# A change to a kernel

A Trainium2 kernel in raw Bass. Each change is traced through the code before it is run; then its result is given, and at the end why.

## The inputs

From the reference program:

~~~python
kernel_name = 'mk_vit_tower_cls_d2_tok_img768_r4_c0331a'
~~~

The reference program's inputs, by name, type and shape:

~~~text
x: float32 [4, 3, 64, 64]
cls_tok: float32 [1, 1, 192]
L0_tok_W0: float32 [64, 48]
L0_tok_b0: float32 [64]
L0_tok_W1: float32 [64, 192]
L0_tok_b1: float32 [64]
L0_tok_W2: float32 [64, 768]
L0_tok_b2: float32 [64]
L0_tok_Wf: float32 [192, 192]
L0_tok_bf: float32 [192]
L0_tok_idx0: int32 [4096]
L0_tok_idx1: int32 [1024]
L0_tok_idx2: int32 [256]
L0_attn_sc_token: float32 [1, 196, 192]
L0_attn_W_qkv: float32 [192, 576]
L0_attn_W_proj: float32 [192, 192]
L0_attn_b_proj: float32 [192]
L0_ffn_phi: float32 [192, 32, 32]
L0_ffn_scale: float32 [1]
L0_ffn_w1: float32 [32, 192, 768]
L0_ffn_b1: float32 [32, 768]
L0_ffn_w2: float32 [32, 768, 192]
L0_ffn_b2: float32 [32, 192]
L1_attn_w_in: float32 [576, 192]
L1_attn_b_in: float32 [576]
L1_attn_w_sf: float32 [576, 3]
L1_attn_b_sf: float32 [576]
L1_attn_h: float32 [48, 512]
L1_attn_norm_w: float32 [192]
L1_attn_w_out: float32 [192, 192]
L1_attn_b_out: float32 [192]
L1_ffn_router_w: float32 [192, 8]
L1_ffn_wi: float32 [8, 192, 768]
L1_ffn_wo: float32 [8, 768, 192]
~~~

## The kernel

This version passes the check below. Parts that the changes do not touch are left out, as marked.

~~~python
from contextlib import ExitStack
import concourse.bass as bass
from concourse import mybir
STAGES = 5
P = 128
B = 4
D = 192
DC = 2
DK = D // DC
NP_ = 256
JT = NP_ // P
TAIL = B * JT
NT = TAIL + 1
L = NP_ + 1
QUAD = 32
# ... lines 16 to 23 left out
def bc(ap, axis, n):
    v = ap.unsqueeze(axis)
    return v.broadcast_to([*v.shape[:axis], n, *v.shape[axis + 1:]])
# ... lines 27 to 30 left out
        self.ps = ctx.enter_context(nc.psum_tensor("banks", [P, 8, 512], F32))
# ... lines 32 to 48 left out
    def sb(self, name, shape, dt=F32, ctx=None):
        return (ctx or self.ctx).enter_context(self.nc.sbuf_tensor(name, shape, dt))
    def sem(self, name):
        s = self.nc.alloc_semaphore(name=name)
        if self.in_stage:
            self.stage_sems.append(s)
        return s
# ... lines 56 to 58 left out
class Norm:
# ... lines 60 to 68 left out
    def vector(self, dve, moments_known=False):
# ... lines 70 to 79 left out
        for t in self.order:
            dve.tensor_scalar(k.xn[:, t, :], k.h[:, t, :], k.mv[:, t, 0:1], k.rs[:, t:t + 1],
                              ALU.subtract, ALU.mult).then_inc(self.normed, 1)
# ... lines 83 to 86 left out
    def tensor(self, pe, bank, moments_known=False, ahead=None):
# ... lines 88 to 124 left out
def stage_tok(k, a):
    nc, ps = k.nc, k.ps
    PAIRS_ = B // 2
    with ExitStack() as st:
        def sb(name, shape, dt=F32):
            return k.sb(name, shape, dt, st)
# ... lines 131 to 142 left out
        up = sb("up", [P, NP_])
# ... lines 144 to 356 left out
                for b in range(B):
                    dve.bn_stats(k.stats[:, JT * b, :], k.h[:, JT * b, :]).then_inc(stats, 1)
                dve.wait_ge(cls_in, 16 * B)
                dve.bn_stats(k.stats[:, TAIL, :], k.h[:, TAIL, :]).then_inc(stats, 1)
                dve.wait_ge(hm, 4)
                dve.tensor_copy(k.h[:, JT + 1:3 * JT + 2:2 * JT, :],
                                ps[:, h_bank(1, 1), 0:2 * D].rearrange("q (b d) -> q b d", b=2)).then_inc(hrv, 1)
                dve.wait_ge(hrv, 1)
                for t in (JT + 1, 3 * JT + 1):
                    dve.bn_stats(k.stats[:, t, :], k.h[:, t, :]).then_inc(stats, 1)
                dve.wait_ge(hr, 3)
                for t in (1, 2 * JT + 1):
                    dve.bn_stats(k.stats[:, t, :], k.h[:, t, :]).then_inc(stats, 1)
                dve.wait_ge(stats, NT)
                for t in range(NT):
                    dve.bn_aggr(k.mv[:, t, :], k.stats[:, t, :]).then_inc(moments, 1)
FILL_TOK = 14
HEADS = 12
DH = D // HEADS
HC = 3
HG4 = 4
SC = 196
NK = L + SC
VW = QUAD
K_TILES = ((0, P), (P, P), (2 * P, 99), (2 * P + 98, 99))
V_ROWS = (P, P, 98, 99)
CHUNKS = B * HC
N_ATTN_W = 9 + B
def alloc_attn(k, a, st):
    k.wq = k.sb("wq", [DK, DC, HC * P], F32, st)
    k.wk = k.sb("wk", [DK, DC, HC * P], F32, st)
    k.wv = k.sb("wv", [DK, DC, D], F32, st)
    k.wp = k.sb("wp", [P, HC, D], F32, st)
    k.head_mask = k.sb("head_mask", [P, HC, QUAD], F32, st)
    k.sum_of_row = k.sb("sum_of_row", [P, P], F32, st)
    k.one_row = k.sb("one_row", [P, 1], F32, st)
    k.sct = k.sb("sct", [DK, DC, SC], F32, st)
    k.x2 = k.sb("x2", [DK, DC, B, 98], F32, st)
    k.kt = k.sb("kt", [P, HC, B, NK], F32, st)
    k.vt = k.sb("vt", [P, 3 * B + 1, HEADS * VW], F32, st)
    k.phi_norm = Phi(k, a, lambda name, shape: k.sb(name, shape, F32, st))
    k.s_attn_w = k.sem("attn_weights_loaded")
    k.preload += [(dst, a[n], k.s_attn_w) for dst, n in (
        (k.wq[:, :, :], "wq"), (k.wk[:, :, :], "wk"), (k.wv[:, :, :], "wv"), (k.wp[:, :, :], "wp"),
        (k.head_mask[:, :, :], "head_mask"), (k.sum_of_row[:, :], "sum_of_row"),
        (k.one_row[:, :], "one_row"), (k.sct[:, :, :], "sct"), (k.vt[:, :, :], "vt0"))]
    for b in range(B):
        k.preload += [(k.x2[:, :, b, 1:98], a["sct"][:, :, 0:97], k.s_attn_w)]
def shared_keys(k, pe, ksc_m, v3_m):
    for c in range(HC):
        for d in range(DC):
            mm = pe.matmul(k.ps[:, 1 + c // 2 * 4, c % 2 * 256:c % 2 * 256 + SC], k.wk[:, d, c * P:(c + 1) * P],
                           k.sct[:, d, :], start=d == 0, stop=d == DC - 1)
        mm.then_inc(ksc_m, 1)
    for d in range(DC):
        mm = pe.matmul(k.ps[0:99, 5, 256:256 + D], k.sct[:, d, 97:SC], k.wv[:, d, :],
                       start=d == 0, stop=d == DC - 1)
    mm.then_inc(v3_m, 1)
def copy_shared_keys(k, act, ksc_m, v3_m, ksc_r, v3_r):
    act.wait_ge(ksc_m, HC)
    act.wait_ge(v3_m, 1)
    for c in range(HC):
        src = k.ps[:, 1 + c // 2 * 4, c % 2 * 256:c % 2 * 256 + SC]
        act.activation(k.kt[:, c, :, L:NK], bc(src, 1, B), ACT.Identity, bias=k.one_row[:, 0:1]).then_inc(ksc_r, 1)
    act.activation(k.vt[0:99, 3 * B, :].rearrange("p (h v) -> p h v", v=VW)[:, :, 0:DH],
                   k.ps[0:99, 5, 256:256 + D].rearrange("p (h v) -> p h v", v=DH), ACT.Copy).then_inc(v3_r, 1)
def stage_attn(k, a):
    nc, ps = k.nc, k.ps
    with ExitStack() as st:
        def sb(name, shape, dt=F32):
            return k.sb(name, shape, dt, st)
        xq = sb("xq", [DK, DC, B, L])
        qt = sb("qt", [P, HC, B, L])
        kt, vt = k.kt, k.vt
        qc = sb("qc", [P, HC, B, QUAD])
        nmc = sb("nmc", [P, 1])
        blank = sb("blank_rows", [P, ROW])
        pcr = sb("pcr", [P, NK])
        pct = sb("pct", [P, 4, P])
        nm = sb("nm", [P, 2, JT, P])
# ... lines 437 to 446 stand in the diff
        otc = sb("otc", [P, HC, P])
        norm = Norm(k, "attn", (TAIL, *range(TAIL)))
        zero = k.sem("attn_pads_zero")
        blank_r, blanked = k.sem("attn_blank_rows_ready"), k.sem("attn_sorted_rows_blank")
        xq_r, x2_r = k.sem("attn_xq_ready"), k.sem("attn_x2_ready")
        q_m, k_m, v_m, v2_m = (k.sem(f"attn_{n}_product") for n in ("q", "k", "v", "v2"))
        q_r, k_r, v_r, v2_r = (k.sem(f"attn_{n}_ready") for n in ("q", "k", "v", "v2"))
        qc_r, sc_m, nmc_r, pcr_r, pct_m, pct_r = (
# ... lines 455 to 463 stand in the diff
            k.sem(f"attn_next_{n}") for n in ("stats", "moments", "floor", "squares", "rstd", "normed"))
        with nc.Block() as block:
            @block.sync
            def _(sp):
                sp.wait_ge(blank_r, 2)
                for t in range(ST):
                    sp.dma_start(k.sorted_x[t * P:(t + 1) * P, :], blank[:, :]).then_inc(blanked, 16)
                sp.wait_ge(blanked, 16 * ST)
            @block.gpsimd
            def _(pool):
                norm.gpsimd(pool)
                pool.memset(blank[:, 0:ROW - 1], 0.0).then_inc(blank_r, 1)
# ... lines 476 to 485 stand in the diff
                for n in range(CHUNKS):
                    b, c = n // HC, n % HC
                    for i in range(4):
                        g, t = i % 2 * 2, i // 2 * 2
                        s, kr = 4 * n + i, P if i < 2 else 99
                        if s == 0:
                            pool.wait_ge(pct_r, 2)
                        if n >= 1:
                            pool.wait_ge(pv, 4 * n - 2 if i < 2 else 4 * n)
                        at = QUAD * b + 4 * c + g
                        pool.tensor_copy(pt[0:kr, s % 4, :, :, NP_],
                                         pct[0:kr, t:t + 2, at:at + 2].rearrange("p t g -> p g t")
# ... lines 498 to 511 stand in the diff
                def q_product(b, c, bank):
                    for d in range(DC):
                        mm = pe.matmul(ps[:, bank, 0:L], k.wq[:, d, c * P:(c + 1) * P], xq[:, d, b, :],
                                       start=d == 0, stop=d == DC - 1)
                    mm.then_inc(q_m, 1)
                def k_product(b, c, bank):
                    for d in range(DC):
                        mm = pe.matmul(ps[:, bank, 0:L], k.wk[:, d, c * P:(c + 1) * P], xq[:, d, b, :],
                                       start=d == 0, stop=d == DC - 1)
                    mm.then_inc(k_m, 1)
                def v_product(b, bank):
                    for t in range(JT):
                        for d in range(DC):
                            mm = pe.matmul(ps[:, bank, t * D:(t + 1) * D], xq[:, d, b, t * P:(t + 1) * P],
                                           k.wv[:, d, :], start=d == 0, stop=d == DC - 1)
                    mm.then_inc(v_m, 1)
                def v2_product(b, bank):
                    for d in range(DC):
                        mm = pe.matmul(ps[0:98, bank, 0:D], k.x2[:, d, b, :], k.wv[:, d, :],
                                       start=d == 0, stop=d == DC - 1)
                    mm.then_inc(v2_m, 1)
                pe.wait_ge(x2_r, 1)
                for b in range(B - 1):
                    for c in range(HC):
                        if b > 0:
                            pe.wait_ge(q_r, (b - 1) * HC + c + 1)
                        else:
                            pe.wait_ge(xq_r, 2 + c)
                        q_product(b, c, c)
                    for c in range(HC):
                        if b > 0:
                            pe.wait_ge(k_r, (b - 1) * HC + c + 1)
                        elif c == 0:
                            pe.wait_ge(xq_r, NORM_BANKS)
                        elif c == 2:
                            pe.wait_ge(k.s_phi_unit, 3)
                        k_product(b, c, 3 + c)
                    if b > 0:
                        pe.wait_ge(v_r, b)
                    v_product(b, 6)
                    if b > 0:
                        pe.wait_ge(v2_r, b)
                    v2_product(b, 7)
                def scores(m, q):
                    n, i = m // 4, m % 4
                    b, c, j, g = n // HC, n % HC, i // 2, i % 2 * 2 + q
                    if m >= 1:
                        pe.wait_ge(maxed, 2 * (m - 1) + q + 1)
                    row = slice(QUAD * g, QUAD * (g + 1))
                    pe.matmul(ps[:, q, 0:NK], qt[row, c, b, j * P:(j + 1) * P], kt[row, c, b, :],
                              start=True, stop=True).then_inc(score, 1)
                def max_rows(n):
# ... lines 564 to 569 stand in the diff
                        mm = pe.matmul(ps[:, 7, j * P:(j + 1) * P], nm[:, n % 2, j, :], k.ident[:, :],
                                       start=True, stop=True)
                    mm.then_inc(mrow, 1)
                def scores_t(n, i, u, q):
                    b, c, s, g = n // HC, n % HC, 4 * n + i, i % 2 * 2 + q
                    at, kr = K_TILES[i // 2 * 2 + u]
                    row = slice(QUAD * g, QUAD * (g + 1))
                    return pe.matmul(ps[0:kr, 2 + s % 2 * 2 + q, u * NP_:(u + 1) * NP_],
                                     kt[row, c, b, at:at + kr], qa[row, n % 2, :], start=True, stop=True)
                def both_scores(n, i):
                    s = 4 * n + i
                    ahead = s + 5
                    if ahead < 4 * CHUNKS:
                        scores(ahead, 0)
                    if i == 0:
                        pe.wait_ge(qa_r, n + 1)
                    if s >= 2:
                        pe.wait_ge(exped, s - 1)
                    scores_t(n, i, 0, 0)
                    if ahead < 4 * CHUNKS:
                        scores(ahead, 1)
                    scores_t(n, i, 0, 1)
                    scores_t(n, i, 1, 0)
                    scores_t(n, i, 1, 1).then_inc(scored_t, 1)
                def values(n, t):
                    b, c = n // HC, n % HC
                    s = 4 * n + t // 2 * 2
                    pe.wait_ge(exped, s + 2)
                    pe.wait_ge(cls_in, s + 2)
                    if t == 0 and n >= 1:
                        pe.wait_ge(oc_r, n)
                    if t == 0 and n == 0:
                        pe.wait_ge(pct_r, 2)
                    tile, vr = 3 * b + t if t < 3 else 3 * B, V_ROWS[t]
                    for g in range(HG4):
                        at = (4 * c + g) * VW
# ... lines 606 to 611 stand in the diff
                    for j in range(JT):
                        for c in range(HC):
                            mm = pe.matmul(ps[:, 7, j * D:(j + 1) * D], ot[:, b % 2, c, j * P:(j + 1) * P],
                                           k.wp[:, c, :], start=c == 0, stop=c == HC - 1)
                    mm.then_inc(proj, 1)
                def cls_sums():
                    pe.wait_ge(clso_r, CHUNKS)
                    pe.matmul(ps[:, 6, 0:CHUNKS], k.sum_of_row[:, :],
                              clso[:, :, :].rearrange("p b c -> p (b c)"), start=True, stop=True).then_inc(csum, 1)
                def cls_project():
                    pe.wait_ge(otc_r, 1)
                    for c in range(HC):
                        mm = pe.matmul(ps[:, 5, 0:D], otc[:, c, :], k.wp[:, c, :], start=c == 0, stop=c == HC - 1)
                    mm.then_inc(proj_c, 1)
                LAST = B - 1
                pe.wait_ge(zero, 2)
                pe.wait_ge(q_r, HC * LAST)
                pe.wait_ge(k_r, HC * LAST)
                for q in range(2):
                    scores(0, q)
                q_product(LAST, 0, 2)
                q_product(LAST, 1, 3)
                for q in range(2):
                    scores(1, q)
                q_product(LAST, 2, 4)
                k_product(LAST, 0, 5)
                for q in range(2):
                    scores(2, q)
                pe.wait_ge(q_r, HC * LAST + 2)
                k_product(LAST, 1, 2)
                k_product(LAST, 2, 3)
                for q in range(2):
                    scores(3, q)
                pe.wait_ge(q_r, HC * B)
                v_product(LAST, 4)
                pe.wait_ge(k_r, HC * LAST + 1)
                v2_product(LAST, 5)
                pe.wait_ge(qc_r, 1)
                pe.wait_ge(k_r, HC * B)
                pe.wait_ge(v_r, LAST)
                for c in range(HC):
                    for b in range(B):
                        mm = pe.matmul(ps[QUAD * b:QUAD * (b + 1), 6, 0:NK], qc[:, c, b, :], kt[:, c, b, :],
                                       start=c == 0, stop=c == HC - 1)
                mm.then_inc(sc_m, 1)
                pe.wait_ge(v2_r, LAST)
                max_rows(0)
                for q in range(2):
                    scores(4, q)
                pe.wait_ge(v_r, B)
                pe.wait_ge(v2_r, B)
                keep_busy(k, pe, 2, 3)
                pe.wait_ge(pcr_r, 1)
                for t in range(4):
                    at, kr = K_TILES[t]
                    mm = pe.transpose(ps[0:kr, 6, t * P:(t + 1) * P], pcr[:, at:at + kr], k.ident[:, :])
                mm.then_inc(pct_m, 1)
                for n in range(CHUNKS):
                    for i in range(4):
# ... lines 671 to 676 stand in the diff
                            values(n - 1, i + 2)
                        if i == 0 and n > HC and n % HC == 1:
                            project(n // HC - 1)
# ... lines 680 to 685 stand in the diff
                project(B - 1)
            @block.scalar
            def _(act):
                k.phi_norm.diagonals(act)
                act.wait_ge(norm.turned, 1)
                cls = ps[0:DK, B, 0:2 * P].rearrange("p (c q) -> p c q", c=DC)[:, :, 0:P:QUAD]
                act.activation(xq[:, :, :, NP_], cls, ACT.Copy).then_inc(xq_r, 1)
                act.activation(k.x2[:, :, :, 0], cls, ACT.Copy).then_inc(x2_r, 1)
                for g in range(B):
                    act.wait_ge(norm.turned, 2 * g + 3)
                    act.activation(xq[:, :, g, 0:NP_].rearrange("p c (t q) -> p t c q", t=JT),
                                   ps[0:DK, g, :].rearrange("p (t c q) -> p t c q", t=JT, c=DC),
                                   ACT.Copy).then_inc(xq_r, 1)
                for b in range(B):
                    for c in range(HC):
                        act.wait_ge(q_m, b * HC + c + 1)
                        act.activation(qt[:, c, b, :], ps[:, c if b < B - 1 else 2 + c, 0:L], ACT.Copy,
                                       scale=DH ** -0.5).then_inc(q_r, 1)
                    act.wait_ge(v_m, b + 1)
                    act.activation(
                        vt[:, 3 * b:3 * b + 2, :].rearrange("p t (h v) -> p t h v", v=VW)[:, :, :, 0:DH],
                        ps[:, 6 if b < B - 1 else 4, 0:JT * D].rearrange("p (t h v) -> p t h v", t=JT, v=DH),
                        ACT.Copy).then_inc(v_r, 1)
                act.wait_ge(nmc_r, 1)
                act.activation(pcr[:, :], ps[:, 6, 0:NK], ACT.Exp, bias=nmc[:, 0:1]).then_inc(pcr_r, 1)
                act.wait_ge(pct_m, 1)
                act.activation(pct[:, 0:2, :], ps[:, 6, 0:2 * P].rearrange("p (t q) -> p t q", t=2),
                               ACT.Copy).then_inc(pct_r, 1)
                act.activation(pct[0:99, 2:4, :], ps[0:99, 6, 2 * P:4 * P].rearrange("p (t q) -> p t q", t=2),
                               ACT.Copy).then_inc(pct_r, 1)
                def copy_out(n):
                    act.wait_ge(pv, 4 * n + 4)
                    if n >= 2:
                        act.wait_ge(ot_r, n - 1)
                        act.wait_ge(clso_r, n - 1)
                    act.activation(oc[:, n % 2, :], ps[:, 6, 0:L], ACT.Copy).then_inc(oc_r, 1)
                for n in range(CHUNKS):
                    for i in range(4):
                        s, kr = 4 * n + i, P if i < 2 else 99
                        act.wait_ge(scored_t, s + 1)
                        if n >= 1:
                            act.wait_ge(pv, 4 * n - 2 if i < 2 else 4 * n)
                        at = 2 + s % 2 * 2
                        act.activation(pt[0:kr, s % 4, :, :, 0:NP_],
                                       ps[0:kr, at:at + 2, :].rearrange("p g (t q) -> p g t q", t=2),
                                       ACT.Exp).then_inc(exped, 1)
                        if i == 1 and n >= 1:
                            copy_out(n - 1)
                copy_out(CHUNKS - 1)
            @block.vector
            def _(dve):
                norm.vector(dve, moments_known=True)
                k.phi_norm.scale(dve, 5)
                def copy_k(b, c, bank):
                    dve.wait_ge(k_m, b * HC + c + 1)
                    dve.tensor_scalar(kt[:, c, b, 0:L], ps[:, bank, 0:L], k.one_row[:, 0:1], None,
                                      ALU.add).then_inc(k_r, 1)
                def copy_v2(b, bank):
                    dve.wait_ge(v2_m, b + 1)
                    dve.tensor_copy(
                        vt[0:98, 3 * b + 2, :].rearrange("p (h v) -> p h v", v=VW)[:, :, 0:DH],
                        ps[0:98, bank, 0:D].rearrange("p (h v) -> p h v", v=DH)).then_inc(v2_r, 1)
                for b in range(B - 1):
                    for c in range(HC):
                        copy_k(b, c, 3 + c)
                    copy_v2(b, 7)
                dve.wait_ge(zero, 2)
                def negmax(m):
                    n, j, p = m // 4, m % 4 // 2, m % 2
                    if n >= 2:
                        dve.wait_ge(mrow, n - 1)
                    for q in range(2):
                        dve.wait_ge(score, 2 * m + q + 1)
                        at = QUAD * (2 * p + q) + DH
                        dve.tensor_reduce(nm[:, n % 2, j, at:at + 1], ps[:, q, 0:NK], AXX, ALU.max,
                                          negate=True).then_inc(maxed, 1)
                def less_max(n):
                    dve.wait_ge(mrow, n + 1)
                    dve.tensor_tensor(qa[:, n % 2, :], qt[:, n % HC, n // HC, 0:NP_], ps[:, 7, 0:NP_],
                                      ALU.add).then_inc(qa_r, 1)
                negmax(0)
                negmax(1)
                copy_k(B - 1, 0, 5)
                negmax(2)
                copy_k(B - 1, 1, 2)
                copy_k(B - 1, 2, 3)
                negmax(3)
                dve.wait_ge(q_r, HC * B)
                dve.tensor_tensor(qc[:, :, :, :], bc(k.head_mask[:, :, :], 2, B),
                                  bc(qt[:, :, :, NP_], 3, QUAD), ALU.mult).then_inc(qc_r, 1)
                copy_v2(B - 1, 5)
                dve.wait_ge(sc_m, 1)
# ... lines 778 to 794 stand in the diff
                    dve.tensor_tensor(hh, hh, ps[:, 7, 0:JT * D].rearrange("p (j d) -> p j d", j=JT),
                                      ALU.add).then_inc(h_r, 1)
                for n in range(CHUNKS):
                    for i in range(4):
                        if i == 3 and n + 1 < CHUNKS:
# ... lines 800 to 809 stand in the diff
                            b = n // HC - 1
                            done = slice(JT * b, JT * (b + 1))
                            dve.wait_ge(h_r, b + 1)
                            for t in range(JT * b, JT * (b + 1)):
                                dve.bn_stats(k.stats[:, t, :], k.h[:, t, :]).then_inc(next_stats, 1)
                            for t in range(JT * b, JT * (b + 1)):
                                dve.wait_ge(next_stats, t + 1)
                                dve.bn_aggr(k.mv[:, t, :], k.stats[:, t, :]).then_inc(next_moments, 1)
                            dve.wait_ge(next_moments, JT * (b + 1))
                            dve.tensor_scalar(k.vmin[:, done], k.mv[:, done, 1], L2_TINY, L2_TINY * LN_EPS, ALU.mult,
                                              ALU.add).then_inc(next_floor, 1)
                            dve.wait_ge(next_floor, b + 1)
                            dve.scalar_tensor_tensor(k.vd[:, done], k.mv[:, done, 1], float(D), k.vmin[:, done],
                                                     ALU.mult, ALU.max).then_inc(next_squares, 1)
                        if i == 1 and n > HC and n % HC == 2:
                            b = n // HC - 1
                            dve.wait_ge(next_rstd, b + 1)
# ... lines 827 to 840 stand in the diff
                add_projection(B - 1)
def layout_attn(i):
    import numpy as np
    def rows(w):
        return w.reshape(DC, DK, -1).transpose(1, 0, 2)
    def quarters(w):
        o = np.zeros((D, HEADS, QUAD), w.dtype)
        o[:, :, :DH] = w.reshape(D, HEADS, DH)
        return rows(o.reshape(D, HC * P))
    w = i["L0_attn_W_qkv"]
    wp = np.zeros((HC, HG4, QUAD, D), np.float32)
    wp[:, :, :DH] = i["L0_attn_W_proj"].reshape(HC, HG4, DH, D)
    wp[0, 0, DH] = i["L0_attn_b_proj"]
    mask = np.zeros((P, HC, QUAD), np.float32)
    for h in range(HEADS):
        mask[QUAD * (h % 4):QUAD * (h % 4) + DH, h // 4, h] = 1
    row = np.arange(P)
    sums = (row[:, None] == row[None, :] // QUAD * QUAD + DH).astype(np.float32)
    return {
        "wq": quarters(w[:, 0:D]), "wk": quarters(w[:, D:2 * D]), "wv": rows(w[:, 2 * D:]),
        "wp": wp.reshape(HC, P, D).transpose(1, 0, 2),
        "sct": rows(np.ascontiguousarray(i["L0_attn_sc_token"][0].T)),
        "head_mask": mask, "sum_of_row": sums,
        "vt0": np.broadcast_to((np.arange(HEADS * VW) % VW == DH).astype(np.float32), (P, 3 * B + 1, HEADS * VW)),
        "one_row": (row % QUAD == DH).astype(np.float32).reshape(P, 1),
    }
EX = 32
SL = 32
ES = EX * SL
HID = 768
HJ = HID // P
R = P // SL
EC = EX // R
L2_TINY = 1e-24
SA, SB = P, D - P
HES = ES // 2
PAIR_N = EX // 2
W1N = 3 * HID
W2N = 2 * HJ * D
EARLY1 = 3
EARLY2 = 2
PRING = 4
def alloc_soft(k, a, st):
    k.phi = k.sb("phi", [P, ES + HES], F32, st)
    k.pair_w1 = [k.sb(f"soft_pair_w1_{r}", [P, W1N], F32, st) for r in range(EARLY1)]
    k.pair_w2 = [k.sb(f"soft_pair_w2_{r}", [P, W2N], F32, st) for r in range(EARLY2)]
    k.b1 = k.sb("soft_b1", [P, EX, HJ], F32, st)
    k.scale = k.sb("soft_scale", [P, 1], F32, st)
    k.s_phi = k.sem("soft_phi_loaded")
    k.s_phi_unit = k.sem("soft_phi_unit")
    k.s_w1 = [k.sem(f"soft_w1_loaded{r}") for r in range(PRING)]
    k.s_w2 = [k.sem(f"soft_w2_loaded{r}") for r in range(PRING)]
    k.s_soft = k.sem("soft_small_loaded")
    k.preload += [(k.b1[:, :, :], a["sb1"], k.s_soft)]
    for r in range(EARLY1):
        k.preload_late += [(k.pair_w1[r][:, :], a["spair1"][r], k.s_w1[r])]
    for r in range(EARLY2):
        k.preload_late += [(k.pair_w2[r][:, :], a["spair2"][r], k.s_w2[r])]
class Phi:
    def __init__(self, k, a, sb):
        self.k, self.a = k, a
        self.halves = sb("phi_halves", [P, 2])
        self.ss = sb("phi_ss", [P, EC])
        self.ssm = sb("phi_ss_max", [P, EC])
        self.rn = sb("phi_rnorm", [P, EC])
        self.rs = sb("phi_rnorm_scaled", [P, EC])
        self.diag = sb("phi_diag", [P, EC, P])
        self.halves_r = k.sem("phi_halves_ready")
        self.sq_r, self.ss_m, self.ss_r, self.ssm_r, self.rn_r, self.rs_r, self.diag_r, self.wide_m = (
            k.sem(f"phi_{n}") for n in ("squares", "ss", "ss_copied", "ss_max", "rnorm", "rnorm_scaled",
                                        "diag", "spread"))
    def load(self, sp):
        k = self.k
        sp.dma_start(k.phi[:, :], self.a["phi"]).then_inc(k.s_phi, 16)
        sp.dma_start(k.scale[:, :], self.a["sscale"].broadcast_to([P, 1])).then_inc(k.s_phi, 16)
    def clear(self, pool):
        pool.memset(self.halves[:, :], 0.0).then_inc(self.halves_r, 1)
        pool.wait_ge(self.halves_r, 1)
        for c in range(2):
            pool.memset(self.halves[c * SB:(c + 1) * SB, c:c + 1], 1.0).then_inc(self.halves_r, 1)
# ... lines 921 to 961 left out
    def scale(self, dve, bank):
        k = self.k
        dve.wait_ge(self.wide_m, 1)
        dve.tensor_tensor(k.phi[:, 0:ES], k.phi[:, 0:ES], k.ps[:, bank:bank + 2, :].rearrange("p c n -> p (c n)"),
                          ALU.mult).then_inc(k.s_phi_unit, 1)
        for c in range(2):
            half = slice(c * SB, (c + 1) * SB)
            dve.tensor_tensor(k.phi[half, ES:ES + HES], k.phi[half, ES:ES + HES], k.ps[half, bank + c, :],
                              ALU.mult).then_inc(k.s_phi_unit, 1)
def stage_soft(k, a):
    nc, ps = k.nc, k.ps
# ... lines 973 to 977 left out
def soft_dispatch(k, a, slots, cwt):
    nc, ps = k.nc, k.ps
# ... lines 980 to 985 left out
    with ExitStack() as st:
        def sb(name, shape, dt=F32):
            return k.sb(name, shape, dt, st)
# ... lines 989 to 1017 left out
        with nc.Block() as block:
# ... lines 1019 to 1037 left out
            def _(pool):
# ... lines 1039 to 1041 left out
                for n, t in enumerate(ORDER):
# ... lines 1043 to 1045 left out
                    pool.tensor_tensor(cw[:, n % 2, :].rearrange("p (e s) -> p e s", e=EX),
                                       ex[:, n % EXR, :].rearrange("p (e s) -> p e s", e=EX),
                                       bc(f0[:, t, :], 2, SL), ALU.mult).then_inc(cw_r, 1)
# ... lines 1049 to 1158 left out
            def _(dve):
# ... lines 1160 to 1166 left out
                dve.tensor_scalar(k.vmin[:, late], k.mv[:, late, 1], L2_TINY, L2_TINY * LN_EPS, ALU.mult,
                                  ALU.add).then_inc(vmin_r, 1)
                dve.wait_ge(vmin_r, 1)
                dve.scalar_tensor_tensor(k.vd[:, late], k.mv[:, late, 1], float(D), k.vmin[:, late], ALU.mult,
                                         ALU.max).then_inc(vd_r, 1)
                dve.wait_ge(rstd, 1)
                for t in LATE:
                    dve.tensor_scalar(k.xn[:, t, :], k.h[:, t, :], k.mv[:, t, 0:1], k.rs[:, t:t + 1],
                                      ALU.subtract, ALU.mult).then_inc(normed, 1)
                def shift(n):
# ... lines 1177 to 1183 left out
                    dve.tensor_tensor(ex[:, n % EXR, :].rearrange("p (e s) -> p e s", e=EX), x,
                                      bc(me[:, t, :], 2, SL), ALU.subtract).then_inc(sub, 1)
                    dve.tensor_reduce(ngm[:, t:t + 1], me[:, t, :], AXX, ALU.max,
                                      negate=True).then_inc(ngm_r, 1)
                def weights(n):
# ... lines 1189 to 1194 left out
                    dve.scalar_tensor_tensor(fs[:, t, :], f0[:, t, :], 1.0, se[:, t, :], ALU.mult,
                                             ALU.mult, accum_out=z[:, t:t + 1]).then_inc(fs_r, 1)
                    dve.reciprocal(g[:, t, :], se[:, t, :]).then_inc(g_r, 1)
                    dve.wait_ge(fs_r, n + 1)
                    dve.reciprocal(zi[:, t:t + 1], z[:, t:t + 1]).then_inc(zi_r, 1)
# ... lines 1200 to 1205 left out
                    dve.tensor_tensor(dst.rearrange("p (e s) -> p e s", e=EX), e3,
                                      bc(g[:, t, :], 2, SL), ALU.mult).then_inc(dw_r, 1)
                def copy_slots(m):
# ... lines 1209 to 1216 left out
                    dve.scalar_tensor_tensor(dst, cls.rearrange("p (e s) -> p e s", s=SL), k.xt[:, u // 2, at:at + 1],
                                             ps[:, 6 + m % 2, :].rearrange("p (e s) -> p e s", s=SL),
                                             ALU.mult, ALU.add).then_inc(sl_r, 1)
# ... lines 1220 to 1227 left out
def soft_experts(k, a, slots, cwt):
    nc, ps = k.nc, k.ps
    slots_a, slots_b = slots
    with ExitStack() as st:
# ... lines 1232 to 1246 left out
        with nc.Block() as block:
# ... lines 1248 to 1331 left out
            def _(dve):
# ... lines 1333 to 1352 left out
                def normalize(n, t):
                    dve.wait_ge(next_rstd, n + 1)
                    dve.tensor_scalar(k.xn[:, t, :], k.h[:, t, :], k.mv[:, t, 0:1], k.rs[:, t:t + 1],
                                      ALU.subtract, ALU.mult).then_inc(next_normed, 1)
# ... lines 1357 to 1396 left out
        def sb(name, shape):
            return k.sb(f"hy_{name}", shape, F32, st)
# ... lines 1399 to 1422 left out
def hyena_inputs(k, a, x):
    nc, ps = k.nc, k.ps
    with ExitStack() as st:
        def sb(name, shape, dt=F32):
            return k.sb(name, shape, dt, st)
# ... lines 1428 to 1440 left out
        with nc.Block() as block:
# ... lines 1442 to 1510 left out
            def _(act):
                copy_turned(k, act, x_turned, xt_ready)
                act.wait_ge(pad, 1)
                def bias(q):
                    if q >= 2:
                        act.wait_ge(c2, q - 1)
                    for c in range(3):
                        act.wait_ge(um, 3 * q + c + 1)
                        src = ps[0:DK, 3 * (q % 2) + c, 0:512 if c < 2 else B]
                        dst = u[:, q % 2, 2 * c:2 * c + 2, 3:3 + NP_] if c < 2 else u[:, q % 2, :, 2]
# ... lines 1521 to 1547 left out
            def _(dve):
                dve.wait_ge(w_in, 80)
                dve.wait_ge(pad, 1)
                for q in range(UC):
                    dve.wait_ge(ur, 3 * q + 3)
                    o = uc[:, q - 2, :, :] if q >= 2 else u0[:, q, :, :]
                    dve.tensor_scalar(o, u[:, q % 2, :, 0:L], wsf[:, q, 0:1], bsf[:, q:q + 1],
                                      ALU.mult, ALU.add).then_inc(c0, 1)
                    dve.wait_ge(c0, q + 1)
                    dve.scalar_tensor_tensor(o, u[:, q % 2, :, 1:1 + L], wsf[:, q, 1:2], o, ALU.mult,
                                             ALU.add).then_inc(c1, 1)
                    dve.wait_ge(c1, q + 1)
                    dve.scalar_tensor_tensor(o, u[:, q % 2, :, 2:2 + L], wsf[:, q, 2:3], o, ALU.mult,
                                             ALU.add).then_inc(c2, 1)
def hyena_mix(k, a, x, out):
    nc, ps = k.nc, k.ps
# ... lines 1564 to 1567 left out
    with ExitStack() as st:
        def sb(name, shape, dt=F32):
            return k.sb(name, shape, dt, st)
# ... lines 1571 to 1592 left out
        with nc.Block() as block:
# ... lines 1594 to 1608 left out
            def _(pool):
                def outer(g, s):
                    part = slice(g * GN * CH, (g + 1) * GN * CH)
                    pool.tensor_tensor(
                        kv[:, g % 2, s, :].rearrange("p (n i m) -> p n i m", n=HG, i=CH)
                        .rearrange("p n i (b j) -> p (n i) b j", j=CH),
                        bc(x.x1[:, s, part].rearrange("p (m b) -> p m b", b=B), 3, CH),
                        bc(x.v[:, s, part].rearrange("p (n m) -> p n m", n=HG), 2, CH).rearrange(
                            "p n i (b j) -> p n i b j", j=CH),
                        ALU.mult).then_inc(kv_r, 1)
                k.route.clear(pool)
                pool.memset(zero[:, :], 0.0).then_inc(zeroed, 1)
                pool.tensor_tensor(kvc[:, :].rearrange("p (i b j) -> p i b j", i=CH, b=B),
                                   bc(x.x1c[:, :].rearrange("p (i b) -> p i b", i=CH), 3, CH),
                                   bc(x.vc[:, :].rearrange("p (j b) -> p b j", j=CH), 1, CH),
                                   ALU.mult).then_inc(kvc_r, 1)
                for g in range(NG):
# ... lines 1626 to 1629 left out
                    if g == 1:
                        pool.wait_ge(w_in, 80)
                        pool.tensor_tensor(k.h[:, :, :], k.h[:, :, :], bc(bout[:, :], 1, NT),
# ... lines 1633 to 1732 left out
            def _(dve):
                dve.wait_ge(kvc_r, 1)
                dve.tensor_tensor(kvz[:, :, :, :], bc(x.own[:, :, :], 3, KC),
                                  bc(bc(kvc[:, :], 1, 2), 1, NG), ALU.mult).then_inc(kvz_r, 1)
                for m in range(PAIRS):
# ... lines 1738 to 1743 left out
                    dve.tensor_tensor(prod[:, m % 3, :], ps[:, m % CR, 0:L], x.xrep[:, g % 2, m % GP_, :],
                                      ALU.mult).then_inc(gated, 1)
                dve.wait_ge(ms_m, NG)
                dve.tensor_scalar(mse[:, :], ps[:, MS, 0:NT], 1.0 / D, RMS_EPS, ALU.mult, ALU.add).then_inc(mse_r, 2)
                for c in range(NG):
                    dve.wait_ge(y_r, c + 1)
                    dve.tensor_scalar(yc[:, c, :], tail[:, :], y[:, c, 0:1], None, ALU.mult).then_inc(yc_r, 1)
                dve.wait_ge(rms_r, 1)
                dve.wait_ge(h1, 1)
                def add(tile, col, src):
                    dve.scalar_tensor_tensor(k.route.rows[:, ORDER_R.index(tile), D:2 * D], src, rms[:, col:col + 1],
                                             k.h[:, tile, :], ALU.mult, ALU.add).then_inc(h2, 1)
# ... lines 1756 to 1824 left out
class Route:
    def __init__(self, k, st):
        def sb(name, shape, dt=F32):
            return k.sb(f"route_{name}", shape, dt, st)
        self.k = k
        self.rw = sb("router_w", [DK, DC, SE])
        self.tri = sb("before", [P, P])
# ... lines 1832 to 1863 left out
        def sem(name):
            return k.sem(f"route_{name}")
# ... lines 1866 to 1912 left out
    def center(self, dve):
        lo, hi = GROUPS_R[0]
        dve.wait_ge(self.rstd, 1)
        dve.scalar_tensor_tensor(self.nmr[:, :], self.mv[:, lo:hi, 0], -1.0, self.rs[:, lo:hi], ALU.mult, ALU.mult
                                 ).then_inc(self.nmr_r, 1)
    def normalize(self, dve):
# ... lines 1919 to 1921 left out
        for n in range(lo, hi):
            dve.tensor_scalar(self.rows[:, n, 0:D], self.rows[:, n, D:2 * D], self.mv[:, n, 0:1], self.rs[:, n:n + 1],
                              ALU.subtract, ALU.mult).then_inc(self.normed, 1)
# ... lines 1925 to 1928 left out
    def vector(self, dve):
        k, ps = self.k, self.k.ps
# ... lines 1931 to 1935 left out
        dve.tensor_tensor(self.sh[:, :, :], logits, bc(self.lm[:, :], 2, SE), ALU.subtract).then_inc(self.shifted, 1)
        dve.wait_ge(self.shifted, 1)
        self.routed(dve, dve.scalar_tensor_tensor(self.eqd[:, :, 0:SE], self.sh[:, :, :], 0.0, self.desc[:, :, :],
                                                  ALU.is_equal, ALU.mult))
        self.routed(dve, dve.tensor_reduce(self.first[:, :], self.eqd[:, :, :], AXX, ALU.max))
        dve.tensor_tensor(self.oh[:, :, :], self.eqd[:, :, 0:SE], bc(self.first[:, :], 2, SE),
# ... lines 1942 to 1947 left out
        dve.reciprocal(self.rows[:, :, 2 * D], self.psum[:, :]).then_inc(self.top_r, 1)
        dve.wait_ge(self.total, 1)
        total = ps[:, 5, 0:SE]
        self.routed(dve, dve.tensor_tensor(self.many[:, :, :], bc(total, 2, TOKEN_TILES), self.steps[:, :, :],
                                           ALU.is_gt))
        self.routed(dve, dve.tensor_reduce(self.tiles_of[:, :], self.many[:, :, :], AXX, ALU.add))
        self.routed(dve, dve.tensor_tensor(self.bl[:, :, :], bc(self.tiles_of[:, :], 1, SE), self.lower[:, :, :],
                                           ALU.mult))
        self.routed(dve, dve.tensor_reduce(self.base[:, :], self.bl[:, :, :], AXX, ALU.add))
        dve.wait_ge(self.rank, 1)
        self.routed(dve, dve.tensor_tensor(self.place[:, :, 0:SE],
                                           ps[:, 7, 0:NT * SE].rearrange("p (t e) -> p t e", t=NT),
                                           bc(self.base[:, :], 1, NT), ALU.add))
        self.routed(dve, dve.tensor_tensor(self.place[:, :, 0:SE], self.place[:, :, 0:SE], self.oh[:, :, :], ALU.mult))
        self.routed(dve, dve.tensor_reduce(self.dest[:, :], self.place[:, :, :], AXX, ALU.add))
        dve.tensor_copy(self.desti[:, :], self.dest[:, :]).then_inc(self.dest_r, 1)
        self.routed(dve, dve.scalar_tensor_tensor(self.end[:, :], self.tiles_of[:, :], float(P), self.base[:, :],
                                                  ALU.mult, ALU.add))
        self.routed(dve, dve.tensor_tensor(self.te[:, :, :], self.tile_no[:, :, :], bc(self.end[0:1, :], 1, ST),
# ... lines 1967 to 1984 left out
        k, ps = self.k, self.k.ps
# ... lines 1986 to 2032 left out
        k, ps = self.k, self.k.ps
# ... lines 2034 to 2046 left out
class Tiles:
    def __init__(self, k, out, st):
        def sb(name, shape, dt=F32):
            return k.sb(name, shape, dt, st)
# ... lines 2051 to 2082 left out
        k, ps, route = self.k, self.k.ps, self.k.route
# ... lines 2084 to 2129 left out
        k, ps, route = self.k, self.k.ps, self.k.route
# ... lines 2131 to 2148 left out
    def vector(self, dve):
        k, ps, route = self.k, self.k.ps, self.k.route
# ... lines 2151 to 2154 left out
        def finish(t):
# ... lines 2156 to 2159 left out
            dve.scalar_tensor_tensor(self.ys[:, r, :], ps[:, 5 + r, 0:D], route.xs[t % XRING][:, 2 * D:2 * D + 1],
                                     route.xs[t % XRING][:, D:2 * D], ALU.mult, ALU.add).then_inc(self.y_r, 1)
# ... lines 2162 to 2263 left out
~~~

## The check

Each version is built for the chip and then run in the instruction-level simulator with its race detector on. The run must end, and the outputs must be finite and agree with the reference within bounds. A version can fail by a data race, a semaphore race, a deadlock, NaN or inf, wrong values, a read of memory that it has not written, or a refusal by the build. The simulator fills memory that was never written with NaN and refuses most reads of bytes that still belong to an earlier tile. The race detector takes semaphore waits and drains, with what follows from them, as order. Queue order serves between TensorE's matmuls and transposes, except in the row-tile case below; on another engine it does not order a compute instruction's write after an earlier compute instruction's read, whatever the distance. It also counts as data races, when nothing orders them, two engines on one PSUM bank and 32-partition quadrant, reads included; two matmuls from different row tiles of one tiling mode into one bank and quadrant; and two Pool instructions in which different Q7 cores both read or both write the same 16 partitions, the cores being counted from each operand's start partition. A wait on an engine's compute instruction covers its earlier compute instructions. Most reads of SBUF or PSUM bytes last written under another tensor's name are refused, padding included.

## Change 1, to the kernel above

~~~diff
--- before.py
+++ after.py
@@ -437,10 +437,7 @@
         qa = sb("qa", [P, 2, NP_])
         pt = sb("pt", [P, 4, 2, 2, L])
         oc = sb("oc", [P, 2, L])
-        oct_ = sb("oct", [P, NP_])
-        rinv = sb("rinv", [P, 2, NP_ // QUAD])
-        rwide = sb("rwide", [P, 2, NP_])
-        rinvt = sb("rinvt", [P, NP_])
+        rsum = sb("inverse_sums", [P, NP_])
         ot = sb("ot", [P, 2, HC, NP_])
         clso = sb("clso", [P, B, HC])
         rcls = sb("rcls", [P, CHUNKS])
@@ -455,9 +452,8 @@
             k.sem(f"attn_cls_{n}") for n in ("q", "scores", "negmax", "exp", "turned", "pt"))
         score, maxed, mrow, qa_r = (k.sem(f"attn_{n}") for n in ("scores", "negmax", "max_rows", "q_less_max"))
         scored_t, exped, cls_in, pv = (k.sem(f"attn_{n}") for n in ("scores_t", "exp", "cls_columns", "pv"))
-        oc_r, clso_r, sums_t, rinv_r, rwide_r, rinv_b, ot_r = (
-            k.sem(f"attn_{n}") for n in ("out_copied", "cls_out", "sums_turned", "rinv", "rinv_wide",
-                                         "rinv_spread", "ot"))
+        oc_r, clso_r, sums_m, rsum_r, ot_r = (
+            k.sem(f"attn_{n}") for n in ("out_copied", "cls_out", "sums_spread", "sums_inverted", "ot"))
         proj, h_r = k.sem("attn_proj"), k.sem("attn_h_added")
         csum, rcls_r, otc_r, proj_c = (k.sem(f"attn_cls_{n}") for n in ("sums", "rinv", "ot", "proj"))
         next_stats, next_moments, next_floor, next_squares, next_rstd, next_normed = (
@@ -476,10 +472,6 @@
                 pool.memset(blank[:, ROW - 1:ROW], float(B * L)).then_inc(blank_r, 1)
                 pool.memset(nm[:, :, :, :], 0.0).then_inc(zero, 1)
                 pool.memset(otc[:, :, :], 0.0).then_inc(zero, 1)
-                def widen(n):
-                    pool.wait_ge(rinv_r, n + 1)
-                    pool.tensor_copy(rwide[:, n % 2, :].rearrange("p (k q) -> p k q", q=QUAD),
-                                     bc(rinv[:, n % 2, :], 2, QUAD)).then_inc(rwide_r, 1)
                 def save_cls(n):
                     pool.wait_ge(oc_r, n + 1)
                     pool.tensor_copy(clso[:, n // HC, n % HC:n % HC + 1], oc[:, n % 2, NP_:L]).then_inc(clso_r, 1)
@@ -498,14 +490,12 @@
                                          ).then_inc(cls_in, 1)
                         if i == 2 and n >= 1:
                             save_cls(n - 1)
-                            widen(n - 1)
                     if n > HC and n % HC == 1:
                         done = slice(JT * (n // HC - 1), JT * (n // HC))
                         pool.wait_ge(next_squares, n // HC)
                         pool.tensor_tensor(k.rs[:, done], k.vd[:, done], k.half[:, done], ALU.pow
                                            ).then_inc(next_rstd, 1)
                 save_cls(CHUNKS - 1)
-                widen(CHUNKS - 1)
             @block.tensor
             def _(pe):
                 norm.tensor(pe, 7, moments_known=True, ahead=lambda: k.phi_norm.spread(pe, 5))
@@ -564,6 +554,8 @@
                     pe.wait_ge(maxed, 8 * n + 8)
                     if n >= 1:
                         pe.wait_ge(qa_r, n)
+                    if n >= 3:
+                        pe.wait_ge(ot_r, n - 2)
                     if n > HC and n % HC == 2:
                         pe.wait_ge(h_r, n // HC)
                     for j in range(JT):
@@ -606,6 +598,11 @@
                         mm = pe.matmul(ps[QUAD * g:QUAD * (g + 1), 6, 0:L], vt[0:vr, tile, at:at + VW],
                                        pt[0:vr, (s + g // 2) % 4, g % 2, t % 2, :], start=t == 0, stop=t == 3)
                     mm.then_inc(pv, 1)
+                def spread_sums(n):
+                    pe.wait_ge(oc_r, n + 1)
+                    pe.wait_ge(qa_r, min(n + 3, CHUNKS))
+                    pe.matmul(ps[:, 7, 0:NP_], k.sum_of_row[:, :], oc[:, n % 2, 0:NP_],
+                              start=True, stop=True).then_inc(sums_m, 1)
                 def project(b):
                     pe.wait_ge(ot_r, HC * (b + 1))
                     pe.wait_ge(qa_r, min(HC * (b + 1) + 2, CHUNKS))
@@ -671,6 +668,8 @@
                         if i == 3 and n + 1 < CHUNKS:
                             max_rows(n + 1)
                         both_scores(n, i)
+                        if i == 3 and n >= 1:
+                            spread_sums(n - 1)
                         if i >= 2:
                             values(n, i - 2)
                         elif n >= 1:
@@ -680,6 +679,7 @@
                 values(CHUNKS - 1, 2)
                 values(CHUNKS - 1, 3)
                 keep_busy(k, pe, 0, 5)
+                spread_sums(CHUNKS - 1)
                 cls_sums()
                 cls_project()
                 keep_busy(k, pe, 0, 4)
@@ -778,17 +778,12 @@
                 dve.tensor_reduce(nmc[:, 0:1], ps[:, 6, 0:NK], AXX, ALU.max, negate=True).then_inc(nmc_r, 1)
                 less_max(0)
                 negmax(4)
-                def invert_sums(n):
-                    dve.wait_ge(oc_r, n + 1)
-                    dve.transpose(oct_[:, :], oc[:, n % 2, 0:NP_]).then_inc(sums_t, 1)
-                    dve.wait_ge(sums_t, n + 1)
-                    dve.reciprocal(rinv[:, n % 2, :], oct_[:, DH:NP_:QUAD]).then_inc(rinv_r, 1)
                 def divide(n):
-                    dve.wait_ge(rwide_r, n + 1)
-                    dve.transpose(rinvt[:, :], rwide[:, n % 2, :]).then_inc(rinv_b, 1)
-                    dve.wait_ge(rinv_b, n + 1)
-                    dve.tensor_tensor(ot[:, n // HC % 2, n % HC, :], oc[:, n % 2, 0:NP_],
-                                      rinvt[:, :], ALU.mult).then_inc(ot_r, 1)
+                    dve.wait_ge(sums_m, n + 1)
+                    dve.reciprocal(rsum[:, :], ps[:, 7, 0:NP_]).then_inc(rsum_r, 1)
+                    dve.wait_ge(rsum_r, n + 1)
+                    dve.tensor_tensor(ot[:, n // HC % 2, n % HC, :], oc[:, n % 2, 0:NP_], rsum[:, :],
+                                      ALU.mult).then_inc(ot_r, 1)
                 def add_projection(b):
                     dve.wait_ge(proj, b + 1)
                     hh = k.h[:, b * JT:(b + 1) * JT, :]
@@ -800,10 +795,8 @@
                             less_max(n + 1)
                         if 4 * n + i + 5 < 4 * CHUNKS:
                             negmax(4 * n + i + 5)
-                        if i == 2 and n >= 1:
-                            invert_sums(n - 1)
-                        if i == 3 and n >= 1:
-                            divide(n - 1)
+                        if i == 0 and n >= 2:
+                            divide(n - 2)
                         if i == 1 and n > HC and n % HC == 1:
                             add_projection(n // HC - 1)
                         if i == 2 and n > HC and n % HC == 1:
@@ -827,14 +820,14 @@
                             for t in range(JT * b, JT * (b + 1)):
                                 dve.tensor_scalar(k.xn[:, t, :], k.h[:, t, :], k.mv[:, t, 0:1], k.rs[:, t:t + 1],
                                                   ALU.subtract, ALU.mult).then_inc(next_normed, 1)
-                invert_sums(CHUNKS - 1)
+                divide(CHUNKS - 2)
+                divide(CHUNKS - 1)
                 dve.wait_ge(csum, 1)
                 dve.reciprocal(rcls[:, :], ps[:, 6, 0:CHUNKS]).then_inc(rcls_r, 1)
                 dve.wait_ge(rcls_r, 1)
                 dve.tensor_tensor(otc[:, :, 0:P:QUAD], clso[:, :, :].rearrange("p b c -> p c b"),
                                   rcls[:, :].rearrange("p (b c) -> p c b", b=B),
                                   ALU.mult).then_inc(otc_r, 1)
-                divide(CHUNKS - 1)
                 dve.wait_ge(proj_c, 1)
                 dve.tensor_tensor(k.h[:, TAIL, :], k.h[:, TAIL, :], ps[:, 5, 0:D],
                                   ALU.add).then_inc(h_r, 1)
~~~

### Trace

1. The diff, hunk by hunk.
 - Buffers: `oct_`, `rinv`, `rwide` and `rinvt` go; `rsum` `[P, NP_]` comes, a single slot.
 - Semaphores: `sums_t`, `rinv_r`, `rwide_r`, `rinv_b` go; `sums_m`, `rsum_r` come.
 - Pool: `widen` goes, with its wait on `rinv_r`.
 - `max_rows(n)`: for `n >= 3` it waits `ot_r` n-2. Bank 7.
 - `spread_sums(n)`: a new matmul of `k.sum_of_row` by `oc[:, n % 2, 0:NP_]` into `ps[:, 7, 0:NP_]`.
 - PE loop: `spread_sums(n - 1)` at i == 3, n >= 1; `spread_sums(CHUNKS - 1)` after the loop.
 - DVE: `invert_sums` goes; `divide` reads bank 7 into `rsum`, then multiplies. It runs as `divide(n - 2)` at i == 0.
 - DVE tail: `divide(10)`, `divide(11)` come before the `csum` wait.

2. Arithmetic of the new matmul. `sum_of_row` is 1 where the row equals `col // QUAD * QUAD + DH`, so output row r receives row 32*(r//32)+16 of `oc`. `vt0` holds 1 in column DH = 16 of every 32-wide head, so that row holds the softmax sum. All 128 rows of bank 6 columns 0:L are written by `values` for four g, and `copy_out` copies them whole. `sum_of_row` is preloaded and already feeds `cls_sums`. A 128x256 fp32 output is 1 KiB, inside one bank. The reciprocal has one PSUM input and an SBUF output, legal for VectorE. The multiply has both inputs in SBUF from partition 0. No NaN source here, and space shrinks.

3. Does `spread_sums` overwrite maxima that `less_max` still reads? At PE trip n, `max_rows(n+1)` is issued, then `both_scores(n, 3)`, then `spread_sums(n-1)` with `pe.wait_ge(qa_r, min(n + 3, CHUNKS))`. With argument n-1 this is n+2, the count that `less_max(n+1)` leaves. At n=1: `qa_r` 3, given by `less_max(2)`. The line closes it.

4. Does `max_rows` overwrite sums that `divide` still reads? `max_rows(m)` runs at trip m-1, and the last spread before it is `spread_sums(m-3)` at trip m-2. Its wait `ot_r` m-2 is `divide(m-3)`, which increments after the reciprocal. m=3: `ot_r` 1, `divide(0)`. m=11: `ot_r` 9, `divide(8)`. Closed, for every m that exists.

5. `project(b)` at n = 4, 7, 10 waits `ot_r` 3, 6, 9 and `qa_r` 5, 8, 11. At n=4 the previous spread is `spread_sums(2)`, consumed by `divide(2)`, which makes `ot_r` 3. `add_projection(0)` reads bank 7 and raises `h_r`; `max_rows(5)` waits `h_r` 1. Closed.

6. Is there a cycle? At n=4 PE stops in `project(0)` for `divide(2)`, which DVE issues at n=4, i=0 after `negmax(21)`. That needs `scores(21, q)`, issued by `both_scores(4, 0)` before `project(0)`. `spread_sums(n-1)` needs `copy_out(n-1)`: `pv` 4n, raised at PE trip n, i=1, and `ot_r` n-2, i.e. `divide(n-3)`, fed at PE trip n-2. `less_max(n+1)` on DVE needs `max_rows(n+1)`, issued just before. In the tail, `divide(10)` needs `sums_m` 11 from trip 11, and `divide(11)` needs `sums_m` 12, issued before `cls_sums`. `copy_out(11)` needs `ot_r` 10, available from DVE trip 11. No cycle.

7. What keeps one spread from overwriting the sums of the previous one? `spread_sums(n)` itself waits only `oc_r` n+1 and `qa_r`. In the steady state the protection comes through `max_rows(n+2)`, earlier on the same queue: `ot_r` n, i.e. `divide(n-1)`. For n=1: `max_rows(3)` waits `ot_r` 1, good. For n=9: `max_rows(11)` waits `ot_r` 9, `divide(8)`, good.

8. The last trips. At PE trip 11, `if i == 3 and n + 1 < CHUNKS` is false, so no `max_rows(12)` runs. `spread_sums(10)` then has `oc_r` 11 and `qa_r` min(13, 12) = 12. `qa_r` 12 is `less_max(11)`, issued on DVE at n=10, i=3, before `divide(9)` at n=11, i=0. `oc_r` 11 is `copy_out(10)`, which waits `ot_r` 9, i.e. `divide(8)`. Neither covers the reciprocal of `divide(9)`, which reads bank 7 after `sums_m` 10.

9. Could another wait on PE cover `divide(9)`? At trip 11 `ahead` is 49 and up, so no `scores` and no `maxed` wait. `exped` comes from ACT, whose waits there are `scored_t`, `pv` and `copy_out(10)`'s `ot_r` 9 and `clso_r` 9. `cls_in` comes from Pool, whose last DVE wait is `next_squares` 3, from DVE trip 10, i=2. `values(10, ·)` and `values(11, ·)` wait `exped`, `cls_in` and `oc_r` only. `project(2)` waited `ot_r` 9. So `ot_r` 10 reaches PE nowhere before the write.

10. The final spread. `spread_sums(11)` waits `oc_r` 12; `copy_out(11)` waits `ot_r` 10, so `divide(9)` is covered, but `divide(10)`'s reciprocal of bank 7 needs `ot_r` 11 and is not. The bodies of `keep_busy` are left out; its printed calls name other banks and nothing printed shows a wait. The PSUM page of the Trainium skill says a TensorE write against a VectorE access of one bank and quadrant collides, so semaphores must guard the bank.

11. `rsum` has one slot. The write in `divide(n)` follows the read by `divide(n-1)`'s multiply on the same engine, which queue order does not settle. Through step 7 it is ordered for n up to 9. For n = 10 and 11 the same missing `ot_r` leaves a write after an unordered read.

12. The other removed waits: `oc` reuse still rests on `ot_r` and `clso_r` in `copy_out`; `ot` half reuse at `divide(6)` follows `spread_sums(6)`, queued on PE after `project(0)`. `cls_sums` writes bank 6 after `oc_r` 12. These hold.

13. Forecast: addresses, values and progress hold, but the last two spreads lose the order that `max_rows` supplied, leaving bank 7 (and `rsum`) with unordered accesses on every schedule. A race detector that follows waits should report a data race, before any wrong number matters.

Verdict before the run: it fails with a data race (chance of passing: 4 in 100).

### Result

The version failed with a data race.

~~~text
PsumBankConflict: PSUM bank conflict (core 0): PE WRITE(banks) and the earlier DVE READ(banks) both use PSUM bank 7, partitions 0-31, and nothing orders them: the earlier instruction is DVE instruction #204 and engine PE is only synchronized with DVE instructions through #203.
Prior Instruction I-2297 : DVE Reciprocal wait:S[attn_sums_spread]>=10 out=[dt.float32@inverse_sums_set:[[256, 128], [1, 256]]] in=[dt.float32@banks_set+3584:[[4096, 128], [1, 256]]]  update:S[attn_sums_inverted]++1
Current Instruction I-1614 :  PE Matmult wait:S[attn_q_less_max]>=12 out=[dt.float32@banks_set+3584:[[4096, 128], [1, 256]]] in=[dt.float32@oc_set:[[514, 128], [1, 256]], dt.float32@sum_of_row_set:[[128, 128], [1, 128]]] start_tensor_calc=True stop_tensor_calc=True tile_size=(128, 128) tile_position=(0, 0)  update:S[attn_sums_spread]++1
~~~

## Trying a fix

Step 8 found this: I-1614 is `spread_sums(10)`, whose printed wait is `qa_r` 12, while I-2297, with its wait on `sums_m` 10, is `divide(9)`'s reciprocal, DVE #204, one past the #203 that PE knows. Steps 10 and 11 name its siblings, `spread_sums(11)` against `divide(10)` and the reuse of `rsum`.

~~~diff
--- before.py
+++ after.py
@@ -600,4 +600,6 @@
                     mm.then_inc(pv, 1)
                 def spread_sums(n):
+                    if n >= 1:
+                        pe.wait_ge(ot_r, n)
                     pe.wait_ge(oc_r, n + 1)
                     pe.wait_ge(qa_r, min(n + 3, CHUNKS))
~~~

Each spread now waits for `divide(n - 1)`, so bank 7 and, through `sums_m`, the single `rsum` slot are ordered at every n, both last spreads included. The risk is a cycle. In PE trip n the wait is for `divide(n - 2)`, which needs `sums_m` n - 1 and scores issued by `both_scores(n, 0)`; in the tail `divide(10)` needs `sums_m` 11, already issued. No cycle shows; left-out lines are a small remaining risk. Chance of passing: 93 in 100.

The patched version passed the check.

The run confirms that waiting for `ot_r` n in `spread_sums(n)` leaves no reported race and no deadlock; the patched version was not run on a chip. It cures the fault in one place for both late spreads, and through `sums_m` it also orders `rsum`. Up to n = 9 the wait repeats order already held. Given up: in the last two spreads, overlap with the previous `divide`, its multiply included. The change stays whole.

## Why change 1 failed

The rule is the check's and the Trainium skill's PSUM page's: a TensorE write and a VectorE read of one bank and 32-partition quadrant need an order. Before the change `divide` took its factors from SBUF, through `rwide` and `rinvt`, so no sums stood in bank 7.

By the PSUM page an overlap on the chip raises `PSUM_COLLISION` and spoils reads; by the code an early write would give `divide(9)` the wrong chunk's sums. Whether the timing overlaps was not run.

The trace in hindsight. Step 8 decided it, with step 9 ruling out other waits. Step 7 is incomplete: up to `spread_sums(9)` the unclamped wait on `qa_r` n+3, which `less_max(n + 2)` raises after `divide(n - 1)` on DVE, covers that reader too. From `spread_sums(10)` on, there is no such `less_max`, and the wait, clamped at 12, stops short of `divide(n - 1)`.

The failing run did not report the pair of `spread_sums(11)` and `divide(10)` or the `rsum` reuse of step 11; the patched version orders both. Step 10 rested partly on `keep_busy`, whose body is left out; the reported pair needs nothing from it.

To carry over. When a change makes a new writer share a PSUM bank and its order against the last reader comes through another routine's wait, check the final trips where that routine is skipped and where a `min(..., CHUNKS)` clamp stops the wait from advancing.
